# A change to a kernel

A Trainium2 kernel in raw Bass. Each change is traced through the code before it is run; then its result is given, and at the end why.

## The inputs

The reference program's inputs, by name, type and shape:

~~~text
L0_attn_x: float32 [8, 256, 128]
L0_attn_Wq: float32 [512, 128]
L0_attn_Wk: float32 [512, 128]
L0_attn_Wv: float32 [1024, 128]
L0_attn_Wg: float32 [1024, 128]
L0_attn_Wo: float32 [128, 1024]
L0_attn_gn_weight: float32 [1024]
L0_attn_gn_bias: float32 [1024]
L0_ffn_ln1_g: float32 [128]
L0_ffn_ln1_b: float32 [128]
L0_ffn_w_qkv: float32 [128, 384]
L0_ffn_b_qkv: float32 [384]
L0_ffn_w_o: float32 [128, 128]
L0_ffn_b_o: float32 [128]
L0_ffn_ln2_g: float32 [128]
L0_ffn_ln2_b: float32 [128]
L0_ffn_gate_w: float32 [128, 8]
L0_ffn_gate_b: float32 [8]
L0_ffn_W1: float32 [8, 128, 512]
L0_ffn_b1: float32 [8, 512]
L0_ffn_W2: float32 [8, 512, 128]
L0_ffn_b2: float32 [8, 128]
~~~

## The kernel

This version passes the check below. Parts that the changes do not touch are left out, as marked.

~~~python
from contextlib import ExitStack
import numpy as np
import concourse.bass as bass
from concourse import mybir
F32 = mybir.dt.float32
F32R = mybir.dt.float32r
U32 = mybir.dt.uint32
ALU = mybir.AluOpType
ACT = mybir.ActivationFunctionType
AX = mybir.AxisListType
P = 128
SEQ = 256
D = 128
CT = 4
# ... lines 15 to 23 left out
DW = D + 16
# ... lines 25 to 35 left out
        self.sem, self.per = sem, per
# ... lines 37 to 90 left out
def build(nc, a, out):
# ... lines 92 to 97 left out
    with ctx:
        def sb(name, shape, dt=F32):
            return scope[0].enter_context(nc.sbuf_tensor(name, shape, dt))
        def sg(name, per):
            return Signal(ctx.enter_context(nc.semaphore(name)), per)
# ... lines 103 to 115 left out
        tok = sb("tok", [P, 2, 2, NT], U32)
# ... lines 117 to 130 left out
        rows = sb("rows", [P, 2, 2, CT, DW])
# ... lines 132 to 143 left out
        sidx = sb("sidx", [P, 2, 2, CT], U32)
# ... lines 145 to 148 left out
        before = sb("before", [1, E, E])
# ... lines 150 to 158 left out
        eidx = sb("eidx", [1, TILES], U32)
        pidx = sb("pidx", [1, TILES], U32)
        moe_only = ExitStack()
        scope[0] = moe_only
        wpack = sb("wpack", [P, E, WROW])
        moe_only.close()
        scope[0] = ctx
        yT = sb("yT", [P, 2, HR, SEQ])
        vr = sb("vr", [P, 2, 2, HR * P])
        sc = sb("sc", [P, 2, 3 * P])
        zh = sb("zh", [P, SEQ], F32R)
        ost = sb("ost", [P, 2, 2, 6])
        omv = sb("omv", [P, 2, 2, 2])
        ors = sb("ors", [P, 2, 2, 2])
        ffn_only = ExitStack()
        scope[0] = ffn_only
        scope[0] = tiles_only = ExitStack()
        hTe = sb("hTe", [P, 2, P])
        hid = sb("hid", [P, 2, FT, P])
        tiles_only.close()
        scope[0] = ffn_only
        qp = sb("qp", [P, 2, GA, CH], F32R)
        kp = sb("kp", [P, 2, GA, CH], F32R)
        split = ExitStack()
        rw_in = split.enter_context(nc.sbuf_tensor("rw_in", [P, 24, P], F32))
        split.close()
        hT = sb("hT", [P, CH])
        hi = sb("hi", [P, 2, CH], F32R)
        low = sb("low", [P, 2, CH], F32R)
        qm = sb("qm", [P, 2, SEQ], F32R)
        pt = sb("pt", [P, 4, 2, 2 * SEQ])
        ou = sb("ou", [P, 2, SEQ])
        bvb = ou[:, 0, 0:P]
        rec = sb("rec", [P, 2, 2, 4])
        o_tm = sb("o_tm", [P, CT, D])
        oT = sb("oT", [P, CH])
        x1 = sb("x1", [P, CT, D])
        xn = sb("xn", [P, 2, CT, D])
        st2 = sb("st2", [P, CT, 6])
        mv2 = sb("mv2", [P, CT, 2])
        r2 = sb("r2", [P, CT])
        nb2 = sb("nb2", [P, CT])
        h2n = oT
        lg = sb("lg", [P, CT, E])
        top = sb("top", [P, CT, 8])
        tix = sb("tix", [P, CT, 8], U32)
        tif = sb("tif", [P, CT, 2])
        dv = sb("dv", [P, CT])
        ev = sb("ev", [P, CT])
        den = sb("den", [P, 2, CT])
        ffn_only.close()
        scope[0] = ctx
        swap = sb("swap", [P, 2, 4, SEQ])
        sg1 = sb("sg1", [P, HR, SEQ])
        sgT = [sb("sg0", [P, HR, SEQ]), sg1]
        oh = sb("oh", [P, 2, 2, P])
        on = sb("on", [P, 2, SEQ])
        rwql = sb("rwql", [P, 8, P], F32R)
        qr0, kr0 = sb("qr0", [P, 4, SEQ]), sb("kr0", [P, 4, SEQ])
        zl = sb("zl", [P, SEQ], F32R)
        qr1, kr1 = sb("qr1", [P, 4, SEQ]), sb("kr1", [P, 4, SEQ])
        qkr = (qr0, qr1), (kr0, kr1)
        turn = sg1[:].rearrange("p (b h) t -> p b h t", b=2)
        ps = ctx.enter_context(nc.psum_tensor("ps", [P, 8, 512], F32))
        xs_d = nc.dram_tensor("xs", [XPAGES * P, DW], U32, kind="Internal").ap()
        os_d = nc.dram_tensor("os", [4 * NTOK + XPAGES * P, D], F32, kind="Internal").ap()
        ld = {k: ctx.enter_context(nc.semaphore("ld_" + k)) for k in ("x0", "x", "w", "late", "moe", "rwin", "r", "blank")}
        zeroed = sg("zeroed", 0)
        rw_mean = sg("rw_mean", 0)
        rw_mid = sg("rw_mid", 0)
        rw_high = sg("rw_high", 0)
        rw_low = sg("rw_low", 0)
        bob = sg("bob", 0)
        weighted = sg("weighted", 0)
        shifted = sg("shifted", 0)
        picks = sg("picks", 7)
        f = {k: sg("f_" + k, v) for k, v in dict(
            stat=8, rstd=1, rstd_x=1, xn=4, z=4, xnb=1, hTp=1, hT=1, qkp=2, hi=2, low=2, spread=8, strip_q=4, strip_k=4, vps=1, vaug=1,
            s_ps=16, smax=16, mTp=8, qm=8, st_ps=16, pexp=16, pv=8, ou=8, oqp=8, rec=8, o_tm=8, oTp=1, oT=1,
            x1p=1, x1=1, stat2=8, rstd2=1, z2=5, h2Tp=1, h2n=1, lgp=1, lg=1, top=4, tix=4, dv=2, ev=1, gw=4, one=2, taken=1, cum=4,
            half=1, x1c=4, x_done=4, chain=2, chain2=1).items()}
# ... lines 240 to 246 stand in the diff
        r = {k: sg("r_" + k, v) for k, v in dict(
            stat=8, rstd=CB, z=4, chain_z=CB).items()}
        r.update({k: sg("r_" + k, v) for k, v in dict(
            zTp=1, zh=1, zl=1, qkp=4, qk=4, swap_q=64, swap_k=64, swap_sin=4, cos=4, rot=4, vp=4, vr=4, gp=4, sgT=4, scp=8, sc=8, op=8, ost=16, omv=16,
            chain=8, ors=8, oh=16, ohTp=8, on=8, yT=8, wop=1, x_done=1).items()})
        swapped = r["swap_q"], r["swap_k"]
        stored = ctx.enter_context(nc.semaphore("stored"))
        passed = ctx.enter_context(nc.semaphore("passed"))
        x_flat = x_sb[:].rearrange("p n d -> p (n d)")
        x_tok = x_d.rearrange("b (t p) d -> p (b t) d", p=P)
        out_tok = out.rearrange("b (t p) d -> p (b t) d", p=P)
        c_iota, c_page = route[:, 0:E], route[:, E:2 * E]
        c_thr = route[0:1, 2 * E:2 * E + E * TT].rearrange("p (e i) -> p e i", i=TT)
        c_below = route[0:1, 2 * E + E * TT:2 * E + E * TT + E * E].rearrange("p (e k) -> p e k", k=E)
        c_tile = route[0:1, 2 * E + E * TT + E * E:]
        NLD_W, NLD_LATE, NLD_MOE, NLD_R = 6, 5, 2, 4
        block = ctx.enter_context(nc.Block())
        def run_ffn(e, eng, rnd):
            n0 = rnd * NCH
            if rnd == 0:
                eng.pre(e, 0)
            eng.head(e, n0)
            for n in range(n0, n0 + NCH):
                eng.steps(e, n)
        def opens(n):
            return n % NCH == 0
        def closes(n):
            return n % NCH == NCH - 1
        def following(n, s):
            if s < 7:
                return n, s + 1
            return None if closes(n) else (n + 1, 0)
        def preceding(n, s):
            if s:
                return n, s - 1
            return None if opens(n) else (n - 1, 7)
        def two_back(n, s):
            last = preceding(n, s) if s != 1 else None
            return preceding(*last) if last else None
        def settled(n, s):
            return preceding(n, s) if s == 0 or (closes(n) and s == 7) else None
        def run(e, ffn, moe, ret):
            run_ffn(e, ffn, 0)
            moe.experts(e, 0)
            start_ret(e, ret)
            run_ret(e, ret)
            run_ffn(e, ffn, 1)
            moe.experts(e, 1)
        def x_part(c, t):
            return x_flat[:, (c * CT + t) * D:(c * CT + t + 1) * D]
        def score_banks(u):
            return slice(0, 2) if u % 2 == 0 else slice(6, 8)
        def by_scalar(n):
            return n % NCH == NCH - 2
        HT, Q, K, V = 0, 2, 4, 7
        CHAIN = dict(merged=1, attended=3, rows2=4, halved=5, head2=5, logits=6, route=7)
        CLOSING = dict(merged=1, attended=2, rows2=3, halved=7, head2=4, logits=5, route=6)
        def chain(n):
            return CLOSING if closes(n) else CHAIN
        def ranked(n, s):
            return {(2, 6): n - 2, (3, 0): n - 2, (3, 7): n - 1}.get((n % NCH, s))
        RANKED_AT = 64
        def rank_bank(n):
            return ps[:, 5, RANKED_AT:RANKED_AT + (CT + 1) * E]
        DVE_AT = dict(weigh=(0, 0), table1a=(1, 1), attended=(2, 0), rows2=(3, 0), table1b=(3, 1), choose=(5, 1), route=(6, 0), slots=(7, 0),
                      table2a=(8, 1), table2b=(9, 1), halved=(11, 1))
        ACT_AT = dict(merged=(1, 1), head2=(4, 1), weights=(7, 0))
        PE_AT = dict(out_t=(0, 0), merged=(1, 1), attended=(2, 0), head2=(4, 1), logits=(5, 1), ranks=(7, 0))
        OTHERS = CT - 1
        SCATTER_AT = 6
        WEIGHTS_AT = 18
        CENTER_AT, SPLIT_AT = tuple(range(14, 22, 2)), tuple(range(15, 39, 2))
        SPLIT = (8, 9, 10, 11, 0, 1, 2, 3, 4, 5, 6, 7)
        SPREAD = {3: ((0, 0), (0, 1)), 4: ((0, 2), (0, 3)), 5: ((1, 0), (1, 1)), 6: ((1, 2), (1, 3))}
        FIRST_SPREAD = tuple((k, g) for g in range(GA) for k in range(2))
        FIRST_BANK = {HT: 0, Q: 6, K: 7, V: 1}
        SECOND_BANK = {HT: 7, Q: 6, K: 7, V: 6}
        OPENED = {8: HT, 9: Q, 10: K, 11: V}
        STRIP_AT, SCORES_AT = 12, 16
        STRIP_BANK = (7, 6)
        def extra_bank(e_n, slot, first):
            return (SECOND_BANK if e_n else FIRST_BANK)[slot] if first else 5
        def first_spread_bank(i):
            return (2, 3, 5)[i % 3]
        PROJ, OUT = 13, (13, 14)
        SIN, ADD = (15, 16, 17, 18), (19, 20, 21, 22)
        PLAN = (((0,), (1,)), ((2,), (3,)), ((4,), (5,)), ((6,), (SIN[0],)),
                ((7, SIN[1]), (OUT[0], SIN[2])), ((8, SIN[3]), (OUT[1], ADD[0])),
                ((9, ADD[1]), (10, ADD[2])), ((11, ADD[3]), (12,)))
        FIRST = (*range(13), *SIN[0:2], *ADD[0:2], SIN[2], ADD[2], SIN[3], ADD[3])
        LAG = 4
        LAST_HEADS = ((), ((0, (0, 1, 2, 3, 4)),), ((0, (5,)), (1, (0, 1, 2, 3, 4, 5))), ((0, (6,)), (1, (6,))))
        def start_ret(e, eng):
            for p in FIRST:
                eng.piece(e, 0, 0, 0, p)
        def run_ret(e, eng):
            for c in range(NCH):
                eng.steps(e, c, range(2 * HR + (LAG if c == NCH - 1 else 0)), c > 0, c < NCH - 1)
            eng.last_out(e)
        def planned(e, eng, c, u, gap, before, after):
            for p in PLAN[u % HR][gap] if u < 2 * HR else ():
                half = u // HR
                if p not in OUT and (half == 0 or after):
                    eng.piece(e, 2 * c + 1 + half, c + half, 1 - half, p)
                if p in OUT and (half == 1 or before):
                    eng.piece(e, 2 * c - 1 + half, c - 1 + half, 1 - half, p)
        def on_way(u, before):
            return u < 2 * HR and (u >= 0 or before)
        def wait_earlier(e, sig, n, k):
            if sig(n, k) > 0:
                e.wait_ge(sig.sem, sig(n, k))
        def stage_of(t):
            return max(i for i in range(len(PAGES)) if PAGE0[i] <= t)
        def got_rows(c):
            held = (rows[:].rearrange("p r k t d -> p (r k t d)"), xt[:].rearrange("p n d -> p (n d)"))[c // 2]
# ... lines 362 to 368 stand in the diff
                k, i = rnd * TILES + t, stage_of(t)
                if t == PAGE0[i]:
                    for c in range(KNOWN[i - 1] if i else 0, KNOWN[i]):
                        scatter_done(e, rnd * NCH + c)
                    e.wait_ge(m["page"].sem, rnd * len(PAGES) + i + 1)
                if k >= XRING:
                    e.wait_ge(m["xTp"].sem, k - XRING + 1)
                    e.wait_ge(xo[k % 8].sem, 16 * ((k - XRING) // 8 + 1))
                page = e.value_load(pidx[0:1, t:t + 1], min_val=0, max_val=XPAGES - 1)
                e.dma_start(xt[:, k % XRING, :].bitcast(U32), xs_d[bass.ds(page * P, P), :]).then_inc(xl[k % XRING].sem, 16)
            @staticmethod
            def experts(e, rnd):
                for t in range(TILES):
                    SpMoe.load(e, rnd, t)
                    if rnd == 0 and t == 8:
                        e.wait_ge(f["spread"].sem, f["spread"](NCH - 1, 8))
                        e.wait_ge(f["pv"].sem, f["pv"](NCH - 1, 8))
                        e.dma_start(rw_in[:], a["rw"]).then_inc(ld["rwin"], 16)
            @staticmethod
            def outputs_stored(e, rnd):
                for q in range(8):
                    e.wait_ge(xo[q].sem, 16 * (((rnd + 1) * TILES - q + 7) // 8))
            @staticmethod
            def gather(e, rnd, c):
                src = os_d[rnd * 2 * NTOK:(rnd + 1) * 2 * NTOK, :].rearrange("(k c p t) d -> p k c (t d)", k=2, p=P, t=CT)
                for k in range(2):
                    e.dma_start(got_rows(c)[:, k, :, :].rearrange("p t d -> p (t d)"), src[:, k, c, :]).then_inc(gathered[2 * c + k].sem, 16)
        class SpRet:
            @staticmethod
            def last_out(e):
                pass
            @staticmethod
            def piece(e, s, c, bb, p):
                if p in (2, 4):
                    b = p // 2 - 1
                    e.wait_ge(r["qk"].sem, r["qk"](s, p))
                    for i in range(4):
                        lo, other = i * DR // 2, (i ^ 1) * DR // 2
                        e.dma_start(swap[lo:lo + DR // 2, b, :, :], qkr[b][bb][other:other + DR // 2, :, :]).then_inc(swapped[b].sem, 16)
            @staticmethod
            def steps(e, c, steps, before, after):
                for u in steps:
                    if c == 0 and u == 4:
                        SpMoe.gather(e, 0, 3)
                    for gap in range(2):
                        planned(e, SpRet, c, u, gap, before, after)
        def load_experts(e):
            e.dma_start(wpack[:, :, 0:WB2], a["wmoe"]).then_inc(ld["moe"], 16)
            e.dma_start(wpack[:, :, WB2:], a["L0_ffn_b2"].partition_broadcast(P)).then_inc(ld["moe"], 16)
        @block.sync
        def _(e):
            e.dma_start(x_sb[:, 0:CT, :], x_tok[:, 0:CT, :]).then_inc(ld["x0"], 16)
            for dst, src in (
                (ident[:], a["c_ident"]), (vec[:], a["vec"]), (wqk[:], a["wqk"]), (wv[:], a["wv"]), (wo[:], a["L0_ffn_w_o"]), (bo_bc[:], a["L0_ffn_b_o"].partition_broadcast(P)),
            ):
                e.dma_start(dst, src).then_inc(ld["w"], 16)
            e.dma_start(x_sb[:, CT:, :], x_tok[:, CT:, :]).then_inc(ld["x"], 16)
            for dst, src in (
                (route[:], a["c_route"]), (gate_w[:], a["L0_ffn_gate_w"]), (gb_bc[:], a["L0_ffn_gate_b"].partition_broadcast(P)),
                (sums[:].rearrange("p a b -> p (a b)"), a["c_sums"]), (tok[:].rearrange("p r k n -> p (r k n)"), a["c_tok"]),
            ):
                e.dma_start(dst, src).then_inc(ld["late"], 16)
            load_experts(e)
            e.dma_start(rwo[:], a["rwo"]).then_inc(ld["r"], 16)
            e.dma_start(decay[:], a["c_decay"].rearrange("p (h k) -> p h k", h=HR)).then_inc(ld["r"], 16)
            e.dma_start(cos[:], a["c_cos"]).then_inc(ld["r"], 16)
            e.dma_start(sin[:], a["c_sin"]).then_inc(ld["r"], 16)
            e.dma_start(xs_d.rearrange("(p j) d -> p (j d)", p=P), a["c_blank"].rearrange("(p j) d -> p (j d)", p=P)).then_inc(ld["blank"], 16)
            SpMoe.experts(e, 0)
            SpMoe.outputs_stored(e, 0)
            for c in range(3):
                SpMoe.gather(e, 0, c)
            start_ret(e, SpRet)
            run_ret(e, SpRet)
            e.wait_ge(r["x_done"].sem, 2 * NCH)
            load_experts(e)
            SpMoe.experts(e, 1)
            SpMoe.outputs_stored(e, 1)
            for c in range(NCH):
                SpMoe.gather(e, 1, c)
# ... lines 449 to 452 left out
        class PoolFfn:
            @staticmethod
            def selections(e, rnd):
                e.memset(sel[:].bitcast(F32), 0.0).then_inc(picks.sem, 1)
                e.wait_ge(picks.sem, picks(rnd, 1))
                columns = ident[:].rearrange("p (j d g) -> p g j d", d=DK, g=GA)
                for k, part, i in ((0, 0, 0), (0, 0, 1), (0, 1, 2), (1, 0, 0), (1, 0, 2), (1, 1, 1)):
                    e.tensor_copy(sel[:, k, part, :, :].rearrange("p g (j i d) -> p g j i d", i=4, d=DK)[:, :, :, i, :], columns).then_inc(picks.sem, 1)
            @staticmethod
            def pre(e, n):
                b = n % 2
                e.wait_ge(f["stat"].sem, f["stat"](n, 8))
                e.sem_inc(passed)
                e.tensor_scalar(ln_t[:, 1, :], mv[:, b, :, 1], 1.0 + EPS, EPS * EPS, ALU.mult, ALU.add).then_inc(f["chain"].sem, 1)
                e.wait_ge(f["chain"].sem, f["chain"](n, 1))
                e.sem_inc(passed)
                e.tensor_tensor(r12[:, b, :], ln_t[:, 1, :], mhalf[:], ALU.pow).then_inc(f["rstd"].sem, 1)
                e.tensor_scalar(ln_t[:, 0, :], mv[:, b, :, 1], 1.0, EPS, ALU.mult, ALU.add).then_inc(f["chain"].sem, 1)
                e.wait_ge(f["chain"].sem, f["chain"](n, 2))
                e.sem_inc(passed)
                e.tensor_tensor(r1[:, b, :], ln_t[:, 0, :], mhalf[:], ALU.pow).then_inc(f["rstd_x"].sem, 1)
            @staticmethod
            def rstd(e, n):
                e.wait_ge(f["stat2"].sem, f["stat2"](n, 8))
                e.sem_inc(passed)
                e.tensor_scalar(ln_t[:, 5, :], mv2[:, :, 1], 1.0, EPS, ALU.mult, ALU.add).then_inc(f["chain2"].sem, 1)
                e.wait_ge(f["chain2"].sem, f["chain2"](n, 1))
                e.sem_inc(passed)
                e.tensor_tensor(r2[:], ln_t[:, 5, :], mhalf[:], ALU.pow).then_inc(f["rstd2"].sem, 1)
            @staticmethod
            def head(e, n):
                if n == 0:
                    e.wait_ge(ld["w"], 16 * NLD_W)
                    e.wait_ge(f["z"].sem, f["z"](0, 4))
                    PoolFfn.selections(e, 0)
                    e.memset(rows[:, :, :, :, D + 1:DW].rearrange("p r k t w -> p (r k t) w"), 0.0).then_inc(zeroed.sem, 1)
                    PoolFfn.pre(e, n + 1)
            @staticmethod
            def steps(e, n):
                if n == 0:
                    e.wait_ge(bob.sem, 3)
                b = n % 2
                e.wait_ge(f["stat"].sem, f["stat"](n, 8))
                e.wait_ge(f["rstd_x"].sem, f["rstd_x"](n, 1))
                if n >= 2:
                    e.wait_ge(f["x1"].sem, f["x1"](n - 2, 1))
                for t in range(CT):
                    e.tensor_scalar(xn[:, b, t, :], x_part(n % NCH, t), mv[:, b, t, 0:1], r1[:, b, t:t + 1], ALU.subtract, ALU.mult).then_inc(f["xn"].sem, 1)
                e.wait_ge(f["xn"].sem, f["xn"](n, 4))
                e.sem_inc(passed)
                e.tensor_tensor(xn[:, b, :, :], xn[:, b, :, :], bo_bc[:].unsqueeze(1).broadcast_to([P, CT, D]), ALU.add).then_inc(f["xnb"].sem, 1)
                if n % NCH < NCH - 2:
                    PoolFfn.pre(e, n + 2)
                if not opens(n):
                    PoolFfn.rstd(e, n - 1)
                if n % NCH >= 2:
                    PoolMoe.scatter(e, n - 2)
                if not opens(n):
                    PoolFfn.weights(e, n - 1)
                if closes(n):
                    PoolMoe.scatter(e, n - 1)
            @staticmethod
            def weights(e, n):
                mine = slice(CT * (n % NCH), CT * (n % NCH) + CT)
                e.wait_ge(f["ev"].sem, f["ev"](n, 1))
                e.tensor_scalar(den[:, 0, :], ev[:], 2.0, 2.0, ALU.mult, ALU.add).then_inc(f["gw"].sem, 1)
                e.wait_ge(f["gw"].sem, f["gw"](n, 1))
                e.sem_inc(passed)
                e.tensor_tensor(den[:, 1, :], den[:, 0, :], mhalf[:], ALU.pow).then_inc(f["gw"].sem, 1)
                e.wait_ge(f["gw"].sem, f["gw"](n, 2))
                e.sem_inc(passed)
                e.tensor_tensor(gw[:, 0, mine], den[:, 1, :], den[:, 1, :], ALU.mult).then_inc(f["gw"].sem, 1)
                e.wait_ge(f["gw"].sem, f["gw"](n, 3))
                e.sem_inc(passed)
                e.tensor_tensor(gw[:, 1, mine], ev[:], gw[:, 0, mine], ALU.mult).then_inc(f["gw"].sem, 1)
        class PoolMoe:
            @staticmethod
            def scatter(e, n):
                if n == 0:
                    e.wait_ge(ld["blank"], 16)
                    e.wait_ge(zeroed.sem, 5)
# ... lines 534 to 541 stand in the diff
                e.wait_ge(m["osb"].sem, k + 1)
                e.indirect_dma_start(os_d, bass.IndirectOffsetOnAxis(ap=xt[:, k % XRING, D:D + 1].bitcast(U32), axis=0),
                                     osb[:, k % 8, :], None).then_inc(xo[k % 8].sem, 16)
            @staticmethod
            def experts(e, rnd):
                PoolFfn.rstd(e, rnd * NCH + NCH - 1)
                for t in range(TILES):
                    PoolMoe.out(e, rnd, t)
                    if t == SCATTER_AT:
                        PoolMoe.scatter(e, rnd * NCH + NCH - 1)
                    if t == WEIGHTS_AT:
                        PoolFfn.weights(e, rnd * NCH + NCH - 1)
                if rnd == 0:
                    e.wait_ge(m["osb"].sem, TILES)
                    PoolFfn.selections(e, 1)
                    PoolRet.norm(e, 0)
        class PoolRet:
            @staticmethod
            def last_out(e):
                pass
            @staticmethod
            def norm(e, c):
                for bb in range(CB):
                    half = slice(2 * bb, 2 * bb + 2)
                    e.wait_ge(r["stat"].sem, r["stat"](c, 4 * bb + 4))
                    e.sem_inc(passed)
                    e.tensor_scalar(ln_t[:, 0, half], mv[:, 0, half, 1], 1.0, EPS, ALU.mult, ALU.add).then_inc(r["chain_z"].sem, 1)
                    e.wait_ge(r["chain_z"].sem, r["chain_z"](c, bb + 1))
                    e.sem_inc(passed)
                    e.tensor_tensor(r1[:, 0, half], ln_t[:, 0, half], mhalf[:, 0:2], ALU.pow).then_inc(r["rstd"].sem, 1)
            @staticmethod
            def piece(e, s, c, bb, p):
                pass
            @staticmethod
            def steps(e, c, steps, before, after):
                def group_rstd(u):
                    b = u % 2
                    wait_earlier(e, r["oh"], 2 * c, 2 * u - 2)
                    e.wait_ge(r["omv"].sem, r["omv"](2 * c, 2 * u + 2))
                    e.sem_inc(passed)
                    e.tensor_scalar(ors[:, b, 0, :], omv[:, b, :, 1], 1.0, EPS, ALU.mult, ALU.add).then_inc(r["chain"].sem, 1)
                    e.wait_ge(r["chain"].sem, r["chain"](2 * c, u + 1))
                    e.sem_inc(passed)
                    e.tensor_tensor(ors[:, b, 1, :], ors[:, b, 0, :], mhalf[:, 0:2], ALU.pow).then_inc(r["ors"].sem, 1)
                def gate(u):
                    h, bb = u % HR, u // HR % 2
                    e.wait_ge(r["on"].sem, r["on"](2 * c, u + 1))
                    if h == 0:
                        e.wait_ge(r["sgT"].sem, r["sgT"](2 * c, 4 * (u // HR) + 4))
                    e.tensor_tensor(yT[:, bb, h, :], on[:, u % 2, :], sgT[bb][:, h, :], ALU.mult).then_inc(r["yT"].sem, 1)
                for u in steps:
                    if on_way(u - 4, before):
                        gate(u - 4)
                    planned(e, PoolRet, c, u, 0, before, after)
                    if on_way(u - 1, before):
                        group_rstd(u - 1)
                    planned(e, PoolRet, c, u, 1, before, after)
                    if u == 3 and after:
                        PoolRet.norm(e, c + 1)
                    if u in (3, 5) and not after:
                        PoolFfn.pre(e, NCH + (u - 3) // 2)
        @block.gpsimd
        def _(e):
            e.memset(mhalf[:], -0.5).then_inc(zeroed.sem, 1)
            e.memset(vaug[:], 0.0).then_inc(zeroed.sem, 1)
            e.memset(msp[:], 0.0).then_inc(zeroed.sem, 1)
            e.wait_ge(zeroed.sem, 3)
            e.memset(vaug[:, :, 0:CT * HA * VW].rearrange("p b (x w) -> p b x w", w=VW)[:, :, :, DK:DK + 1], 1.0).then_inc(zeroed.sem, 1)
            run(e, PoolFfn, PoolMoe, PoolRet)
        def norm_stats(e, n, src, s_, m_, sig):
            for t in range(CT):
                e.bn_stats(s_[:, t, :], src(t)).then_inc(sig.sem, 1)
            for t in range(CT):
                e.wait_ge(sig.sem, sig(n, t + 1))
                e.sem_inc(passed)
                e.bn_aggr(m_[:, t, :], s_[:, t, :]).then_inc(sig.sem, 1)
        class DveFfn:
            @staticmethod
            def stats(e, n):
                if n >= 2:
# ... lines 622 to 624 left out
            def rows(e, n):
# ... lines 626 to 630 left out
            def pre(e, n):
                DveFfn.stats(e, n)
                DveFfn.rows(e, n)
# ... lines 634 to 664 left out
            def rows2(e, n):
# ... lines 666 to 671 left out
                for t in range(CT) if not by_scalar(n) else ():
                    e.tensor_scalar(rows[:, n % 2, :, t, 0:D], x1[:, t, :].unsqueeze(1).broadcast_to([P, 2, D]), mv2[:, t, 0:1], r2[:, t:t + 1],
# ... lines 674 to 677 left out
                e.tensor_copy(rows[:, n % 2, :, :, D:D + 1].bitcast(U32), tok[:, n // NCH, :, CT * c:CT * c + CT].unsqueeze(3)).then_inc(f["z2"].sem, 1)
# ... lines 679 to 683 left out
            def opened(e, n, u):
# ... lines 685 to 696 left out
                if u == SCORES_AT + 2:
                    DveFfn.rows(e, n + 1)
            @staticmethod
            def head(e, n):
# ... lines 701 to 718 left out
                DveFfn.rows(e, n + 1)
# ... lines 720 to 722 left out
            def steps(e, n):
# ... lines 724 to 726 left out
                for s in range(8):
# ... lines 728 to 753 left out
                    if s == 2 and n % NCH < NCH - 2:
                        DveFfn.rows(e, n + 2)
# ... lines 756 to 1001 left out
        class DveRet:
# ... lines 1003 to 1023 left out
            def rows(e, c):
# ... lines 1025 to 1067 left out
            def steps(e, c, steps, before, after):
# ... lines 1069 to 1082 left out
                for u in steps:
# ... lines 1084 to 1093 left out
                    if u == 6 and after:
                        DveRet.rows(e, c + 1)
# ... lines 1096 to 1101 left out
                    if u == 5 and not after:
                        DveFfn.rows(e, NCH)
# ... lines 1104 to 1109 left out
        class ActFfn:
# ... lines 1111 to 1145 left out
            def rows2(e, n):
                e.wait_ge(shifted.sem, n // NCH + 1)
                for t in range(CT):
                    e.activation(rows[:, n % 2, :, t, 0:D], x1[:, t, :].unsqueeze(1).broadcast_to([P, 2, D]), ACT.Identity,
# ... lines 1150 to 1314 left out
                                 bias=vec[:, GNB + h:GNB + h + 1]).then_inc(r["on"].sem, 1)
# ... lines 1316 to 1335 left out
        class PeFfn:
# ... lines 1337 to 1402 left out
                    e.wait_ge(r["on"].sem, r["on"](2 * NCH, 0))
# ... lines 1404 to 1429 left out
            def head2_t(e, n):
                e.wait_ge(f["z2"].sem, f["z2"](n, 5))
                transposes(e, lambda t: ps[:, 5, t * P:(t + 1) * P], lambda t: rows[:, n % 2, 0, t, 0:D], f["h2Tp"])
# ... lines 1433 to 1786 left out
~~~

## The check

Each version is built for the chip and then run in the instruction-level simulator with its race detector on. The run must end, and the outputs must be finite and agree with the reference within bounds. A version can fail by a data race, a semaphore race, a deadlock, NaN or inf, wrong values, a read of memory that it has not written, or a refusal by the build. The simulator fills memory that was never written with NaN and refuses most reads of bytes that still belong to an earlier tile.

## Change 1, to the kernel above

~~~diff
--- before.py
+++ after.py
@@ -240,7 +240,7 @@
         m = {k: sg("m_" + k, v) for k, v in dict(
             start=4, rankp=1, pick=1, lim=1, slotf=1, sidx=1, table=16, eid=1, page=1,
             xTp=TILES, xT=TILES, ws=TILES, zps=TILES, hid=FT * TILES, outp=TILES, osb=TILES).items()}
-        scattered = [sg("scattered%d" % i, 16 * 2 * CT) for i in range(2)]
+        scattered = [[sg("scattered%d%d" % (i, k), 16 * CT) for k in range(2)] for i in range(2)]
         xl = [sg("xl%d" % i, 0) for i in range(XRING)]
         xo = [sg("xo%d" % i, 0) for i in range(8)]
         gathered = [sg("gat%d" % i, 16) for i in range(8)]
@@ -362,7 +362,8 @@
             at = c % 2 * 2 * CT * DW
             return held[:, at:at + 2 * CH].rearrange("p (k t d) -> p k t d", k=2, d=D)
         def scatter_done(e, n):
-            e.wait_ge(scattered[n % 2].sem, scattered[n % 2](n // 2 + 1, 0))
+            for landed in scattered[n % 2]:
+                e.wait_ge(landed.sem, landed(n // 2 + 1, 0))
         class SpMoe:
             @staticmethod
             def load(e, rnd, t):
@@ -534,8 +535,9 @@
                 e.wait_ge(m["sidx"].sem, m["sidx"](n, 1))
                 for i in range(CT):
                     for k in range(2):
+                        wait_earlier(e, scattered[n % 2][k], n // 2, 16 * i)
                         e.indirect_dma_start(xs_d, bass.IndirectOffsetOnAxis(ap=sidx[:, n % 2, k, i:i + 1], axis=0),
-                                             rows[:, n % 2, k, i, :].bitcast(U32), None).then_inc(scattered[n % 2].sem, 16)
+                                             rows[:, n % 2, k, i, :].bitcast(U32), None).then_inc(scattered[n % 2][k].sem, 16)
             @staticmethod
             def out(e, rnd, t):
                 k = rnd * TILES + t
~~~

### Trace

1. Hunks in order.
 - Hunk 1: `scattered` turns from two Signals (per 16*2*CT = 128) into a 2x2 list of Signals (per 16*CT = 64), named scattered00, 01, 10, 11. Two semaphores are added.
 - Hunk 2: `scatter_done` waits on both Signals of parity n % 2.
 - Hunk 3: `PoolMoe.scatter` gains one `wait_earlier` before each indirect DMA and increments `scattered[n % 2][k]`. The operands `sidx`, `rows` and `xs_d` stay as they were.

2. Hunk 1, semaphore space. The printed allocations are ld 8, singles from `zeroed` to `picks` 9, f 51, m 16, xl XRING, xo 8, gathered 8, r 31, stored and passed 2, and scattered now 4. That is 137 + XRING. `got_rows` takes 2*2*CT*DW = 2304 words out of `xt`, so XRING is probably 16, giving about 153. The Trainium skill's overview page gives 256 semaphores per NeuronCore. Lines 103 to 115 are left out, but two more would have to cross a limit about a hundred away. The names differ in both digits, so none is used twice. Space closes.

3. Hunk 1, arithmetic. `Signal.__call__` is left out. The printed uses fix its shape: `xo` aside, `f["pv"](NCH - 1, 8)` with per 8 and `m["sidx"](n, 1)` with per 1 both read as per*n + k. The old `scattered[n % 2](n // 2 + 1, 0)` gave 128 for n = 0, equal to eight DMAs of 16. The new one gives 64, equal to the four DMAs of one k. The counts agree.

4. Hunk 3, first trip, n = 0. After the waits on `ld["blank"]`, `zeroed` and `m["sidx"]`:
 - i = 0: both targets are 64*0 + 0 = 0, and `if sig(n, k) > 0` skips the wait. Two DMAs go out, one on each semaphore.
 - i = 1: k = 0 waits for 16, k = 1 waits for 16.
 - i = 3: each waits for 48, then its last DMA brings it to 64.
 
 Each wait asks for exactly what has already been issued on that semaphore. Could it never be met? The awaited DMA precedes it in the Pool stream, and nothing later on the Pool is needed for it to land.

5. Middle and last trips. For n = 2, n // 2 = 1: i = 0 waits for 64, the end of chunk 0; i = 3 waits for 112; the end is 128. With NCH = 4, as the gathers of chunks 0 to 2 and then 3 suggest, n = 7 has n // 2 = 3: its waits run 192, 208, 224, 240 and its end is 256. Chunk n = 1 uses the odd-parity pair, starting from 0. Every chunk of one parity increments only its own pair.

6. Can different increments meet one wait? The Trainium skill's DMA page warns that two DMAs in flight on one semaphore can fill an intermediate count with partial completions. Here the wait before each DMA requires the full earlier total, so at most one DMA is in flight per semaphore, and 16*i can only be reached by the i-th whole completion. The two k streams overlap, but on separate semaphores. The line `wait_earlier(e, scattered[n % 2][k], n // 2, 16 * i)` closes this.

7. Hunk 2, consumers. `SpMoe.load` calls `scatter_done` for chunks in the KNOWN ranges; it now waits for 64*(n // 2 + 1) on both k, covering all eight DMAs. A later chunk only raises the counts, so the wait stays true. Waiting on k = 0 alone would have exposed the rows of `xs_d` that the last k = 1 DMA writes; the loop takes both. The reuse waits for `rows` and `sidx` lie in omitted lines (for instance 666 to 671); no printed line uses `scattered` as a bare Signal, so none breaks on the list.

8. Cross-engine cycle? In `PoolMoe.experts`, chunk 3's scatter comes at t == SCATTER_AT = 6, after the outs for t = 0 to 6. SP may be waiting there for chunk 3's scatter. The added waits depend only on earlier scatter DMAs, whose inputs `m["sidx"]` already guarded. The Pool stalls longer, yet no new edge leads back from SP, PE or DVE. No cycle.

9. Memory order. The eight DMAs read the same slices and write the same `xs_d` rows as before, with strictly more order among each k. The k = 0 and k = 1 DMAs remain unordered against each other, as before; the slot indices in `sidx` are unchanged by the diff. Waits stand directly ahead of an indirect DMA on this engine, the form `PoolMoe.out` uses with `m["osb"]`, and `wait_earlier` is a function of `build`, visible inside the class method.

10. Forecast. No fault was found; the change adds order and splits a count consistently. The riskiest new access is the intermediate wait on a DMA semaphore, closed by one DMA in flight per semaphore. The residual risk is an omitted line that uses `scattered` directly. A pass is expected, with a slower scatter.

Verdict before the run: it passes the check (chance of passing: 92 in 100).

### Result

The version passed the check.

## Why change 1 passed

A near version failed with a semaphore race:

~~~text
SemaphoreRace: Pool (I-1706) waits for semaphore $184 scattered0 >= 16, which can be met by Pool (I-1700) (incremented it to 16) and also by Pool (I-1703) (incremented it to 32): on hardware the wait may pass after either.
~~~

From that version to this one:

~~~diff
--- before.py
+++ after.py
@@ -241,5 +241,5 @@
             start=4, rankp=1, pick=1, lim=1, slotf=1, sidx=1, table=16, eid=1, page=1,
             xTp=TILES, xT=TILES, ws=TILES, zps=TILES, hid=FT * TILES, outp=TILES, osb=TILES).items()}
-        scattered = [sg("scattered%d" % i, 16 * 2 * CT) for i in range(2)]
+        scattered = [[sg("scattered%d%d" % (i, k), 16 * CT) for k in range(2)] for i in range(2)]
         xl = [sg("xl%d" % i, 0) for i in range(XRING)]
         xo = [sg("xo%d" % i, 0) for i in range(8)]
@@ -363,5 +363,6 @@
             return held[:, at:at + 2 * CH].rearrange("p (k t d) -> p k t d", k=2, d=D)
         def scatter_done(e, n):
-            e.wait_ge(scattered[n % 2].sem, scattered[n % 2](n // 2 + 1, 0))
+            for landed in scattered[n % 2]:
+                e.wait_ge(landed.sem, landed(n // 2 + 1, 0))
         class SpMoe:
             @staticmethod
@@ -535,8 +536,7 @@
                 for i in range(CT):
                     for k in range(2):
-                        if 2 * i + k >= 2:
-                            wait_earlier(e, scattered[n % 2], n // 2, 16 * (2 * i + k - 1))
+                        wait_earlier(e, scattered[n % 2][k], n // 2, 16 * i)
                         e.indirect_dma_start(xs_d, bass.IndirectOffsetOnAxis(ap=sidx[:, n % 2, k, i:i + 1], axis=0),
-                                             rows[:, n % 2, k, i, :].bitcast(U32), None).then_inc(scattered[n % 2].sem, 16)
+                                             rows[:, n % 2, k, i, :].bitcast(U32), None).then_inc(scattered[n % 2][k].sem, 16)
             @staticmethod
             def out(e, rnd, t):
~~~

The easiest place to break was the intermediate wait on a DMA semaphore. The near version kept one shared `scattered[n % 2]` and waited, from the third DMA of a chunk on, for `16 * (2 * i + k - 1)`. At n = 0, i = 1, k = 0 that is 16, while the two earlier DMAs may both be in flight. The message shows this: Pool I-1706 waits for `scattered0 >= 16`, which I-1700 (to 16) and I-1703 (to 32) can both meet.

The rule comes from the message, and the Trainium skill's DMA page gives the mechanism: two DMAs in flight on one semaphore can fill an intermediate count with parts of both.

Here `then_inc(scattered[n % 2][k].sem, 16)` separates the k streams, and `wait_earlier(e, scattered[n % 2][k], n // 2, 16 * i)` asks for the full earlier total before each DMA. At most one DMA per semaphore is in flight, so only one increment can meet each wait.

The unchanged kernel also put both k on one semaphore, but its `scatter` had no intermediate wait; its printed consumer waits for the chunk's 128. An early pass in the near version would therefore likely only issue a DMA sooner, since that total still had to be reached (not run on a chip).

The trace in hindsight. Step 6 decided it, with the right cause. Step 2 has one false statement and one that is likely false. "takes 2*2*CT*DW = 2304 words out of `xt`": the c = 3 slice starts at 1152 and spans 2 * 512 = 1024, so it reaches 2176. "a limit about a hundred away" is likely false: 8 + 9 + 51 + 16 = 84 semaphores are printed before `scattered0`, and the message numbers it $184, so 100 numbers below it are taken otherwise. With the guessed XRING of 16 the last is likely $252, three below $255. The pass settles that the two extra semaphores fit. Step 3 inferred the left-out `Signal.__call__`, and step 7 rested on left-out users of `scattered`; the pass supports both. Step 9 is false in "The k = 0 and k = 1 DMAs remain unordered against each other": the Pool passes the wait for the k = 1 DMA of i = 0 before it issues the k = 0 DMA of i = 2, so only DMAs issued next to each other stay unordered.

To carry over. When waits are added between DMAs that share a semaphore, check that each wait demands the full total issued so far on that semaphore, or that every issued increment it leaves out is ordered after those it counts, or give each DMA in flight its own.
